# A change to a kernel

A Trainium2 kernel in Tile for eight cores. Each change is traced through the code before it is run; then its result is given, and at the end why.

## The inputs

From the reference program:

~~~python
kernel_name = 'mk_seq_postln_d1_jaxref_r4_46268c'
~~~

The reference program's inputs, by name, type and shape, before any split over the cores:

~~~text
L0_attn_x: bfloat16 [1, 4096, 256]
L0_attn_W_attn: bfloat16 [256, 768]
L0_attn_b_attn: bfloat16 [768]
L0_attn_W_proj: bfloat16 [256, 256]
L0_attn_b_proj: bfloat16 [256]
L0_ffn_w1_w: bfloat16 [1024, 256]
L0_ffn_w1_s: bfloat16 [1024]
L0_ffn_w2_w: bfloat16 [1024, 256]
L0_ffn_w2_s: bfloat16 [1024]
L0_ffn_h1_w: bfloat16 [1024, 1024]
L0_ffn_h1_s: bfloat16 [1024]
L0_ffn_h2_w: bfloat16 [1024, 1024]
L0_ffn_h2_s: bfloat16 [1024]
L0_ffn_w3_w: bfloat16 [256, 1024]
L0_ffn_w3_s: bfloat16 [256]
~~~

## The kernel

This version passes the check below. Lines that stand in the diff are not repeated here, as marked.

~~~python
import ml_dtypes
import numpy as np
import concourse.bass as bass
import concourse.tile as tile
from concourse import mybir
BF = mybir.dt.bfloat16
F32 = mybir.dt.float32
ACT = mybir.ActivationFunctionType
ALU = mybir.AluOpType
T, C, H, D, HID = 4096, 256, 16, 16, 1024
NR = 8
# ... lines 12 to 88 stand in the diff
        tc.tile_pool(name="small", bufs=4) as small,
        tc.tile_pool(name="pp", bufs=3) as ppool,
        tc.tile_pool(name="sps", bufs=3, space=bass.MemoryType.PSUM) as sps,
        tc.tile_pool(name="accps", bufs=1, space=bass.MemoryType.PSUM) as accps,
# ... lines 93 to 109 stand in the diff
        QT = per.tile([128, 4, 512], BF, name="QT")
        V = per.tile([128, 32, 16, 18], BF, name="V")
        yT = per.tile([128, 4, 512], BF, name="yT")
        z32 = per.tile([128, 4, 256], F32, name="z32")
        zT = per.tile([128, 2, 512], BF, name="zT")
        w1T = per.tile([128, 2, HID], BF, name="w1T")
        w2T = per.tile([128, 2, HID], BF, name="w2T")
# ... lines 117 to 272 stand in the diff
            ve = small.tile([128, 1], F32, name="ve")
            rstd = small.tile([128, 1], F32, name="rstd")
            nc.vector.bn_stats(st[:], r)
            nc.vector.bn_aggr(mv[:], st[:])
            nc.vector.tensor_scalar(out=ve[:], in0=mv[:, 1:2], scalar1=1e-5, scalar2=None, op0=ALU.add)
            nc.gpsimd.tensor_tensor(out=rstd[:], in0=ve[:], in1=mhalf[:], op=ALU.pow)
            return mv, rstd
        def u_proj(c):
            def f():
                ps = genps.tile([128, 256], F32, name="psk", tag="gen")
                for g in range(4):
                    nc.tensor.matmul(
                        ps[:], lhsT=yT[:, g, 128 * c : 128 * c + 128], rhs=wp[:, g, :], start=(g == 0), stop=(g == 3)
                    )
                r = rot.tile([128, 256], F32, name="r1", tag="r1")
                nc.vector.tensor_tensor(out=r[:], in0=ps[:], in1=xown[:, c, :], op=ALU.add)
                mv, rstd = layernorm_stats(r[:])
                nc.vector.tensor_scalar(
                    out=z32[:, c, :], in0=r[:], scalar1=mv[:, 0:1], scalar2=rstd[:, 0:1], op0=ALU.subtract, op1=ALU.mult
                )
# ... lines 293 to 299 stand in the diff
                ps = genps.tile([128, 2, 128], BF, name="psx", tag="gen")
# ... lines 301 to 307 stand in the diff
            g2 = rot.tile([128, 8, 384], BF, name="g2", tag="fb", bufs=2)
            pre = rot.tile([128, 8, 384], F32, name="pre", tag="wn_h", bufs=1)
            units = []
            def ua(o):
                def f():
                    ps = sps.tile([128, 2, 512], F32, name="sc", tag="sc")
                    for q, w in ((0, w1T), (1, w2T)):
                        for k in range(2):
                            nc.tensor.matmul(
                                ps[:, q, 0:n], lhsT=w[:, k, 128 * o : 128 * o + 128], rhs=zT[:, k, t0 : t0 + n],
# ... lines 318 to 342 stand in the diff
                        for k in range(8):
                            nc.tensor.matmul(
# ... lines 345 to 352 stand in the diff
                    lo = 128 * c - t0
                    for k in range(8):
                        nc.tensor.matmul(ps[:], lhsT=g2[:, k, lo : lo + 128], rhs=w3T[:, k, :], start=(k == 0), stop=(k == 7))
                    r = rot.tile([128, 256], F32, name="r1", tag="r1")
                    nc.vector.tensor_tensor(out=r[:], in0=ps[:], in1=z32[:, c, :], op=ALU.add)
                    mv, rstd = layernorm_stats(r[:])
# ... lines 359 to 380 stand in the diff
            for g in range(4):
                ts = _tiles(c, g)
                for i, t in enumerate(ts):
                    seq.append((c, g, t, i == 0, i == len(ts) - 1))
        pt = {}
        accs = {}
# ... lines 387 to 421 stand in the diff
                    )
                    started.add(h)
            if last:
                ysb = rot.tile([128, 128], F32, name="ysb", tag="ysb")
                nc.vector.tensor_copy(ysb[:], acc[:, 128 * g : 128 * g + 128])
                den = rot.tile([128, 128], F32, name="den", tag="den")
                nc.vector.stream_shuffle(den[:], ysb[:], [16] * 32)
                rec = rot.tile([128, 128], F32, name="rec", tag="rec")
                nc.vector.reciprocal(rec[:], den[:])
                nc.vector.tensor_tensor(out=yT[:, g, 128 * c : 128 * c + 128], in0=ysb[:], in1=rec[:], op=ALU.mult)
                if g == 3:
                    bg[:0] = [u_proj(c), u_zT(c)]
        started = set()
        acc = accps.tile([128, 512], F32, name="acc")
# ... lines 436 to 477 stand in the diff
            while j < n:
                for q in (j + 1, j + 2):
# ... lines 480 to 488 stand in the diff
                        pv(q)
                        if seq[q][4] and seq[q][1] == 3 and seq[q][0] == 2:
# ... lines 491 to 506 stand in the diff
                every[:], res[:].rearrange("p b c -> p (b c)"), remote_sem=recv, repeat="R p f -> S p R f"
            )
            cc.wait_inc(recv, 16, acquire=[every[:]])
        ov = out.rearrange("o (b u r) c -> u (o b) r c", b=4, u=128, r=8)
        ev = every[:].rearrange("p r (b c) -> p b r c", b=4)
        for b in range(4):
            (nc.sync if b % 2 else nc.scalar).dma_start(out=ov[:, b], in_=ev[:, b])
~~~

## The check

Each version is built for the chip and then run in the instruction-level simulator with its race detector on. The run must end, and the outputs must be finite and agree with the reference within bounds. A version can fail by a data race, a semaphore race, a deadlock, NaN or inf, wrong values, a read of memory that it has not written, or a refusal by the build. The simulator fills memory that was never written with NaN and refuses most reads of bytes that still belong to an earlier tile. Tile gives a tile its slot at its first write; tiles of one tag take their slots in the order in which the code first writes them, while other ready work may be reordered; a deadlock over slots is found when the kernel is built.

## Change 1, to the kernel above

~~~diff
--- before.py
+++ after.py
@@ -12,77 +12,90 @@
 NEG = -30000.0
 def input_shard_spec() -> dict[str, tuple]:
     return {}
-def _np_bf(a):
-    return np.asarray(a, dtype=np.float32).astype(ml_dtypes.bfloat16)
 def _consts():
-    ident = np.eye(128)
-    onehot = np.zeros((128, 16))
-    for s in range(4):
-        onehot[32 * s + np.arange(16), np.arange(16)] = 1
-    mask = np.zeros((NR, 128, 128))
-    p = np.arange(128)
+    mask = np.zeros((NR, 128, 16))
+    p = np.arange(128)[:, None]
     for r in range(NR):
-        for s in range(4):
-            for w in range(16):
-                mask[r, 32 * s + w, :] = np.where(p > 8 * w + r, NEG, 0.0)
+        mask[r] = np.where(p > 8 * np.arange(16)[None, :] + r, 0.0, 1.0)
     j = np.arange(512)
-    posk = np.stack([(j >> 4) << 4, j & 15, np.ones(512)])
-    posq = np.zeros((NR, 3, 512))
-    u = np.arange(512)
-    for r in range(NR):
-        i = 8 * u + r
-        posq[r] = np.stack([(i >> 4) << 4, i & 15, np.ones(512)])
-    ek = np.zeros((3, 8, 4, 128))
-    eq = np.zeros((3, 4, 128))
+    i0 = 8 * np.arange(512)
+    augk = np.zeros((128, 4, 512))
+    augq = np.zeros((128, 4, 512))
+    kc = np.zeros((128, 8, 4))
+    qc = np.zeros((NR, 128, 4))
     for g in range(4):
         for s in range(4):
             slope = 2.0 ** -(4 * g + s + 1)
             b = 32 * s + 16
-            ek[0, :, g, b] = slope
-            ek[2, :, g, b] = slope * 512 * np.arange(8)
-            ek[1, :, g, b + 1] = slope
-            ek[2, :, g, b + 2] = 1
-            ek[2, :, g, b + 3] = 1
-            eq[2, g, b] = 4
-            eq[2, g, b + 1] = 4
-            eq[0, g, b + 2] = -4 * slope
-            eq[1, g, b + 3] = -4 * slope
-    return dict(ident=ident, onehot=onehot, mask=mask, posk=posk, posq=posq, ek=ek, eq=eq)
-def _segments(c, h):
-    segs = []
-    for t in range(8):
-        segs.append((8 * c + t, 16 * t, 128, True))
-    full = [(kb, 0, 128, False) for kb in range(8 * c)]
-    return full + segs
-def _banks(c, h):
+            augk[b, g] = slope * ((j >> 4) << 4)
+            kc[b, :, g] = slope * 512 * np.arange(8)
+            augk[b + 1, g] = slope * (j & 15)
+            augk[b + 2 : b + 4, g] = 1
+            augq[b : b + 2, g] = 1
+            augq[b + 2, g] = -slope * ((i0 >> 4) << 4)
+            augq[b + 3, g] = -slope * (i0 & 15)
+            qc[:, b + 3, g] = -slope * np.arange(NR)
+    f32 = dict(kc=kc.astype(np.float32), qc=qc.astype(np.float32))
+    bf = dict(ident=np.eye(128), mask=mask, augk=augk, augq=augq)
+    bf = {k: np.asarray(v, dtype=np.float32).astype(ml_dtypes.bfloat16) for k, v in bf.items()}
+    return bf | f32
+WIN = [None] * 16
+def _head_banks(c, h):
+    w = WIN[h]
+    items = []
+    for kb in range(8 * c + 8):
+        a = max(0, 16 * (kb - 8 * c))
+        b = 128 if w is None else min(128, 16 * (kb - 8 * c) + 16 + w // 8)
+        if b > a:
+            items.append((kb, a, b))
+    wide = [x for x in items if x[0] < 8 * c]
+    diag = {kb - 8 * c: (kb, a, b) for kb, a, b in items if kb >= 8 * c}
+    order = (0, 1, 7, 2, 6, 3, 5, 4) if w is None else range(8)
     banks, cur, n = [], [], 0
-    for kb, a, b, diag in _segments(c, h):
-        while a < b:
-            if n == 512:
-                banks.append((h, cur, n))
-                cur, n = [], 0
-            w = min(b - a, 512 - n)
-            cur.append((kb, a, a + w, diag, n))
-            n += w
-            a += w
-            diag = False
-    if n:
-        banks.append((h, cur, n))
-    return banks
+    for kb, a, b in wide + [diag[t] for t in order]:
+        if n + b - a > 512:
+            banks.append((h, cur, n))
+            cur, n = [], 0
+        cur.append((kb, a, b, n))
+        n += b - a
+    banks.append((h, cur, n))
+    return [(h, segs, n, [o for kb, a, b, o in segs if kb >= 8 * c]) for h, segs, n in banks]
+def _runs(offs):
+    offs = sorted(offs)
+    runs = []
+    while offs:
+        best = [offs[0]]
+        for o in offs[1:]:
+            st = o - offs[0]
+            r = [offs[0]]
+            while r[-1] + st in offs:
+                r.append(r[-1] + st)
+            if len(r) > len(best):
+                best = r
+        runs.append((best[0], best[1] - best[0] if len(best) > 1 else 16, len(best)))
+        offs = [o for o in offs if o not in best]
+    return runs
 def _tiles(c, g):
-    per = [_banks(c, 4 * g + s) for s in range(4)]
+    per = [_head_banks(c, 4 * g + s) for s in range(4)]
     order = []
     for k in range(max(map(len, per))):
         for s in range(4):
             if k < len(per[s]):
                 order.append(per[s][k])
-    order.sort(key=lambda b: b[2] != 512)
+    order.sort(key=lambda b: -b[2])
     return [order[i : i + 2] for i in range(0, len(order), 2)]
 def kernel(tc: tile.TileContext, ins: dict, outs: list) -> None:
     nc = tc.nc
+    def bass_strided(p, bi, nb, o, st, ct):
+        if o + st * ct <= 512:
+            v = p[:, bi : bi + nb, o : o + st * ct]
+            return v.rearrange("p b (k s) -> p b k s", s=st)[:, :, :, 0:16]
+        lo = 512 - st * ct
+        v = p[:, bi : bi + nb, lo:512]
+        return v.rearrange("p b (k s) -> p b k s", s=st)[:, :, :, o - lo : o - lo + 16]
     x = ins["L0_attn_x"]
     out = outs[0]
-    cst = {k: nc.inline_tensor(_np_bf(v), name="cst_" + k) for k, v in _consts().items()}
+    cst = {k: nc.inline_tensor(v, name="cst_" + k) for k, v in _consts().items()}
     with (
         tc.tile_pool(name="per", bufs=1) as per,
         tc.tile_pool(name="rot", bufs=2) as rot,
@@ -93,17 +106,20 @@
         tc.tile_pool(name="genps", bufs=1, space=bass.MemoryType.PSUM) as genps,
     ):
         ident = per.tile([128, 128], BF, name="ident")
-        onehot = per.tile([128, 16], BF, name="onehot")
-        mask = per.tile([128, 128], BF, name="mask")
-        posk = per.tile([128, 512], BF, name="posk")
-        posq = per.tile([128, 512], BF, name="posq")
-        ek = per.tile([128, 8, 4, 128], BF, name="ek")
-        eq = per.tile([128, 4, 128], BF, name="eq")
+        mask = per.tile([128, 16], BF, name="mask")
+        augk = per.tile([128, 4, 512], BF, name="augk")
+        augq = per.tile([128, 4, 512], BF, name="augq")
+        kct = per.tile([128, 8, 4], F32, name="kct")
+        qct = per.tile([128, 4], F32, name="qct")
+        kc = per.tile([128, 8, 4], F32, name="kc")
+        qc = per.tile([128, 4], F32, name="qc")
+        bcol = per.tile([128, 12], BF, name="bcol")
+        bprow = per.tile([1, 256], BF, name="bprow")
+        cprow = per.tile([1, 256], BF, name="cprow")
         wa = per.tile([128, 2, 768], BF, name="wa")
         wq = per.tile([128, 2, 16, 32], BF, name="wq")
         wk = per.tile([128, 2, 16, 32], BF, name="wk")
         wp = per.tile([128, 4, 256], BF, name="wp")
-        bvb = per.tile([128, 256], BF, name="bvb")
         xown = per.tile([128, 4, 256], BF, name="xown")
         xownT = per.tile([128, 2, 512], BF, name="xownT")
         KT = per.tile([128, 4, T], BF, name="KT")
@@ -117,156 +133,134 @@
         h1T = per.tile([128, 8, HID], BF, name="h1T")
         h2T = per.tile([128, 8, HID], BF, name="h2T")
         w3T = per.tile([128, 8, C], BF, name="w3T")
+        ws = per.tile([128, 4, 8], BF, name="ws")
+        wsf = per.tile([128, 3, 8], F32, name="wsf")
+        s3b = per.tile([128, 256], BF, name="s3b")
         res = per.tile([128, 4, 256], BF, name="res")
-        eps = per.tile([128, 1], F32, name="eps")
         mhalf = per.tile([128, 1], F32, name="mhalf")
         pid = nc.sync.partition_id()
-        xnat = []
-        for ch in range(4):
-            xn = rot.tile([128, 8, 256], BF, name="xn", tag="xn")
-            xnat.append(xn)
+        xs = x.rearrange("o t c -> (o t) c")
+        xTs = {}
+        def load_xT(sc):
+            xTs[sc] = rot.tile([128, 2, 512], BF, name="xT", tag="xT", bufs=8)
+            nc.sync.dma_start_transpose(out=xTs[sc][:], in_=xs[512 * sc : 512 * sc + 512, :])
         wattn = ins["L0_attn_W_attn"]
-        def load_x(ch, eng, halves=2):
-            xv = x.rearrange("o (k p) c -> p (o k) c", p=128)
-            hw = 8 // halves
-            for q in range(halves):
-                eng.dma_start(
-                    out=xnat[ch][:, q * hw : q * hw + hw, :],
-                    in_=xv[:, 8 * ch + q * hw : 8 * ch + q * hw + hw, :],
-                )
-        load_x(0, nc.sync)
+        battn = ins["L0_attn_b_attn"]
         nc.scalar.dma_start(out=wa[:], in_=wattn.rearrange("(k p) n -> p k n", p=128))
-        nc.scalar.dma_start(out=ident[:], in_=cst["ident"][:, :])
+        load_xT(0)
         xr = x.rearrange("o (b u r) c -> (o r) u b c", b=4, u=128, r=8)
         nc.sync.dma_start(out=xown[:], in_=xr[bass.ds(pid, 1)].rearrange("o u b c -> (o u) b c"))
-        nc.gpsimd.memset(posk[:], 0.0)
-        nc.gpsimd.memset(posq[:], 0.0)
-        nc.vector.memset(ek[:], 0.0)
-        nc.gpsimd.memset(eq[:], 0.0)
+        nc.scalar.dma_start(out=augk[:, 0:2], in_=cst["augk"][:, 0:2, :])
+        load_xT(1)
+        nc.scalar.dma_start(out=kct[:], in_=cst["kc"][:, :, :])
+        nc.scalar.dma_start(out=augq[:], in_=cst["augq"][:, :, :])
+        nc.sync.dma_start(out=qct[:], in_=cst["qc"][bass.ds(pid, 1)].rearrange("o p c -> (o p) c"))
+        nc.sync.dma_start(out=mask[:], in_=cst["mask"][bass.ds(pid, 1)].rearrange("o p c -> (o p) c"))
+        nc.scalar.dma_start(out=augk[:, 2:4], in_=cst["augk"][:, 2:4, :])
+        nc.scalar.dma_start(out=ident[:], in_=cst["ident"][:, :])
+        nc.vector.memset(wk[:], 0.0)
         nc.vector.memset(wq[:], 0.0)
-        nc.vector.memset(wk[:], 0.0)
+        nc.vector.memset(bcol[:], 0.0)
+        bview = battn.rearrange("(t g s d) -> s d (t g)", t=3, g=4, s=4)
+        for s in range(4):
+            nc.gpsimd.dma_start(out=bcol[32 * s : 32 * s + 16, :], in_=bview[s])
+        nc.gpsimd.memset(V[:, :, :, 16:17], 1.0)
         nc.gpsimd.memset(wp[:], 0.0)
-        nc.vector.memset(eps[:], 1e-5)
         nc.vector.memset(mhalf[:], -0.5)
-        nc.scalar.dma_start(out=posk[0:3, :], in_=cst["posk"][:, :])
-        nc.scalar.dma_start(out=ek[0:3], in_=cst["ek"][:, :, :, :])
-        nc.scalar.dma_start(out=eq[0:3], in_=cst["eq"][:, :, :])
-        nc.sync.dma_start(out=posq[0:3, :], in_=cst["posq"][bass.ds(pid, 1)].rearrange("o p c -> (o p) c"))
-        nc.sync.dma_start(out=mask[:], in_=cst["mask"][bass.ds(pid, 1)].rearrange("o p c -> (o p) c"))
-        nc.scalar.dma_start(out=onehot[:], in_=cst["onehot"][:, :])
-        battn = ins["L0_attn_b_attn"]
-        nc.gpsimd.dma_start(
-            out=eq[2:3].rearrange("o g (s d) -> o (g s) d", s=4)[:, :, 0:16],
-            in_=battn[0:256].rearrange("(o h d) -> o h d", o=1, d=16),
-        )
+        wav = wa[:].rearrange("p k (t h d) -> p k t h d", t=3, d=16)
+        for k in range(2):
+            nc.vector.tensor_copy(wk[:, k, :, 0:16], wav[:, k, 1])
+        for k in range(2):
+            nc.vector.tensor_scalar(out=wq[:, k, :, 0:16], in0=wav[:, k, 0], scalar1=0.25, scalar2=None, op0=ALU.mult)
         for sc in range(8):
-            nc.gpsimd.dma_start(
-                out=ek[2:3, sc].rearrange("o g (s d) -> o (g s) d", s=4)[:, :, 0:16],
-                in_=battn[256:512].rearrange("(o h d) -> o h d", o=1, d=16),
-            )
-        nc.gpsimd.dma_start(out=bvb[:], in_=battn[512:768].rearrange("(o n) -> o n", o=1).partition_broadcast(128) if False else battn[512:768].rearrange("(o n) -> o n", o=1).to_broadcast([128, 256]))
+            nc.vector.tensor_tensor(out=kc[:, sc, :], in0=kct[:, sc, :], in1=bcol[:, 4:8], op=ALU.add)
+        nc.vector.scalar_tensor_tensor(out=qc[:], in0=bcol[:, 0:4], scalar=0.25, in1=qct[:], op0=ALU.mult, op1=ALU.add)
         wproj = ins["L0_attn_W_proj"].rearrange("(g s d) n -> s d g n", g=4, s=4)
         for s in range(4):
             nc.gpsimd.dma_start(out=wp[32 * s : 32 * s + 16], in_=wproj[s])
-        nc.gpsimd.dma_start(out=wp[16:17, 0, :], in_=ins["L0_attn_b_proj"].rearrange("(o n) -> o n", o=1))
-        for ch in range(4):
-            nc.gpsimd.memset(V[:, 8 * ch : 8 * ch + 8], 0.0)
-            nc.gpsimd.memset(V[:, 8 * ch : 8 * ch + 8, :, 16:17], 1.0)
-        wav = wa[:].rearrange("p k (t h d) -> p k t h d", t=3, d=16)
-        for k in range(2):
-            nc.vector.tensor_copy(wk[:, k, :, 0:16], wav[:, k, 1])
-            nc.vector.tensor_copy(wq[:, k, :, 0:16], wav[:, k, 0])
-        wn = {}
-        for nm, key, nt, wd in (("w1", "w1", 8, 256), ("w2", "w2", 8, 256), ("h1", "h1", 8, 1024), ("h2", "h2", 8, 1024), ("w3", "w3", 2, 1024)):
-            wn[nm] = rot.tile([128, nt, wd], BF, name="wn_" + nm, tag="wn_h" if wd == 1024 and nt == 8 else "wn_s", bufs=1 if wd == 1024 and nt == 8 else 3)
-            wn[nm + "s"] = small.tile([128, nt], BF, name="ws_" + nm, tag="ws", bufs=5)
-            wn[nm + "f"] = small.tile([128, nt], F32, name="wf_" + nm, tag="wf", bufs=5)
-        def load_w(nm):
-            nc.sync.dma_start(out=wn[nm][:], in_=ins["L0_ffn_%s_w" % nm].rearrange("(t p) i -> p t i", p=128))
-            nc.sync.dma_start(out=wn[nm + "s"][:], in_=ins["L0_ffn_%s_s" % nm].rearrange("(t p) -> p t", p=128))
-        def scale_w(nm):
-            nt = 2 if nm == "w3" else 8
-            nc.vector.tensor_scalar(
-                out=wn[nm + "f"][:], in0=wn[nm + "s"][:], scalar1=0.5 if nm == "w2" else 1.0, scalar2=None, op0=ALU.mult
-            )
-            for t in range(nt):
-                nc.gpsimd.tensor_scalar(
-                    out=wn[nm][:, t, :], in0=wn[nm][:, t, :], scalar1=wn[nm + "f"][:, t : t + 1], scalar2=1.0,
-                    op0=ALU.mult, op1=ALU.mult,
-                )
-        xTs = {}
-        def u_xT(sc):
+        nc.gpsimd.dma_start(out=bprow[:], in_=ins["L0_attn_b_proj"].rearrange("(o n) -> o n", o=1))
+        for q, nm in enumerate(("w1", "w2", "h1", "h2")):
+            nc.gpsimd.dma_start(out=ws[:, q, :], in_=ins["L0_ffn_%s_s" % nm].rearrange("(t p) -> p t", p=128))
+        nc.gpsimd.dma_start(
+            out=s3b[:], in_=ins["L0_ffn_w3_s"].rearrange("(o n) -> o n", o=1).to_broadcast([128, 256])
+        )
+        xownr = x.rearrange("o (q r) c -> (o r) q c", r=8)
+        nc.sync.dma_start_transpose(out=xownT[:], in_=xownr[bass.ds(pid, 1)].rearrange("o q c -> (o q) c"))
+        for sc in range(2, 8):
+            load_xT(sc)
+        for nm, dst in (("w1", w1T), ("w2", w2T), ("h1", h1T), ("h2", h2T), ("w3", w3T)):
+            wsrc = ins["L0_ffn_%s_w" % nm]
+            rows = wsrc.shape[0]
+            st = 512 if rows > 512 else rows
+            for q in range(0, rows, st):
+                nc.sync.dma_start_transpose(out=dst[:, :, q : q + st], in_=wsrc[q : q + st, :])
+        wkv = wk[:].rearrange("p k h d -> p k (h d)")
+        wqv = wq[:].rearrange("p k h d -> p k (h d)")
+        def u_K(sc, gp):
             def f():
-                ch, hf = divmod(sc, 2)
-                ps = genps.tile([128, 2, 512], BF, name="psx", tag="gen")
-                for k in range(2):
-                    for b in range(4):
-                        nc.tensor.transpose(
-                            ps[:, k, 128 * b : 128 * b + 128], xnat[ch][:, 4 * hf + b, 128 * k : 128 * k + 128], ident[:]
-                        )
-                xTs[sc] = rot.tile([128, 2, 512], BF, name="xT", tag="xT", bufs=2)
-                nc.vector.tensor_copy(xTs[sc][:], ps[:])
-            return f
-        def u_K(sc, g):
-            def f():
-                ps = genps.tile([128, 512], F32, name="psk", tag="gen")
-                wkv = wk[:].rearrange("p k h d -> p k (h d)")
-                for k in range(2):
-                    nc.tensor.matmul(
-                        ps[:], lhsT=wkv[:, k, 128 * g : 128 * g + 128], rhs=xTs[sc][:, k, :],
-                        start=(k == 0), stop=False,
-                    )
-                nc.tensor.matmul(ps[:], lhsT=ek[:, sc, g, :], rhs=posk[:], start=False, stop=True)
-                nc.vector.tensor_copy(KT[:, g, 512 * sc : 512 * sc + 512], ps[:])
-            return f
-        def u_V(kb2):
-            def f():
-                ps = genps.tile([128, 2, 256], F32, name="psv", tag="gen")
-                for b in range(2):
+                ps = sps.tile([128, 2, 512], F32, name="sc", tag="sc")
+                for q in range(2):
+                    g = 2 * gp + q
                     for k in range(2):
                         nc.tensor.matmul(
-                            ps[:, b, :], lhsT=xTs[kb2 // 4][:, k, 128 * ((kb2 + b) % 4) : 128 * ((kb2 + b) % 4) + 128], rhs=wa[:, k, 512:768],
+                            ps[:, q, :], lhsT=wkv[:, k, 128 * g : 128 * g + 128], rhs=xTs[sc][:, k, :],
                             start=(k == 0), stop=(k == 1),
                         )
-                for b in range(2):
-                    nc.vector.tensor_tensor(
-                        out=V[:, kb2 + b, :, 0:16], in0=ps[:, b].rearrange("p (h d) -> p h d", d=16),
-                        in1=bvb[:].rearrange("p (h d) -> p h d", d=16), op=ALU.add,
-                    )
-            return f
-        def u_xownT():
-            ps = genps.tile([128, 2, 512], BF, name="psx", tag="gen")
-            for k in range(2):
+                for q in range(2):
+                    g = 2 * gp + q
+                    nc.vector.scalar_tensor_tensor(
+                        out=KT[:, g, 512 * sc : 512 * sc + 512], in0=ps[:, q, :], scalar=kc[:, sc, g : g + 1],
+                        in1=augk[:, g, :], op0=ALU.add, op1=ALU.add,
+                    )
+            return 0.86, f
+        def u_V(sc, on_act=False):
+            def f():
+                ps = sps.tile([128, 4, 256], F32, name="scv", tag="sc")
                 for b in range(4):
-                    nc.tensor.transpose(ps[:, k, 128 * b : 128 * b + 128], xown[:, b, 128 * k : 128 * k + 128], ident[:])
-            nc.vector.tensor_copy(xownT[:], ps[:])
-        def u_Q(g):
+                    for k in range(2):
+                        nc.tensor.matmul(
+                            ps[:, b, :], lhsT=xTs[sc][:, k, 128 * b : 128 * b + 128], rhs=wa[:, k, 512:768],
+                            start=(k == 0), stop=(k == 1),
+                        )
+                dst = V[:, 4 * sc : 4 * sc + 4, :, 0:16]
+                src = ps[:].rearrange("p b (h d) -> p b h d", d=16)
+                if on_act:
+                    nc.scalar.copy(out=dst, in_=src)
+                else:
+                    nc.vector.tensor_copy(dst, src)
+            return 0.86, f
+        def u_Q(gp):
             def f():
-                ps = genps.tile([128, 512], F32, name="psk", tag="gen")
-                wqv = wq[:].rearrange("p k h d -> p k (h d)")
-                for k in range(2):
-                    nc.tensor.matmul(
-                        ps[:], lhsT=wqv[:, k, 128 * g : 128 * g + 128], rhs=xownT[:, k, :], start=(k == 0), stop=False
-                    )
-                nc.tensor.matmul(ps[:], lhsT=eq[:, g, :], rhs=posq[:], start=False, stop=True)
-                nc.vector.tensor_scalar(out=QT[:, g, :], in0=ps[:], scalar1=0.25, scalar2=None, op0=ALU.mult)
-            return f
-        def u_wT(nm, dst, it, o0):
-            def f():
-                nt = min(8, 2 if nm == "w3" else 8)
-                ps = genps.tile([128, 8, 128], BF, name="psx", tag="gen")
-                if nm == "w3":
-                    for a in range(4):
-                        for o in range(2):
-                            nc.tensor.transpose(
-                                ps[:, 2 * a + o, :], wn[nm][:, o, 128 * (it + a) : 128 * (it + a) + 128], ident[:]
-                            )
-                    nc.vector.tensor_copy(dst[:, it : it + 4, :].rearrange("p a c -> p (a c)"), ps[:].rearrange("p a c -> p (a c)"))
-                else:
-                    for o in range(8):
-                        nc.tensor.transpose(ps[:, o, :], wn[nm][:, o, 128 * it : 128 * it + 128], ident[:])
-                    nc.vector.tensor_copy(dst[:, it, :], ps[:].rearrange("p a c -> p (a c)"))
-            return f
+                ps = sps.tile([128, 2, 512], F32, name="sc", tag="sc")
+                for q in range(2):
+                    g = 2 * gp + q
+                    for k in range(2):
+                        nc.tensor.matmul(
+                            ps[:, q, :], lhsT=wqv[:, k, 128 * g : 128 * g + 128], rhs=xownT[:, k, :],
+                            start=(k == 0), stop=(k == 1),
+                        )
+                for q in range(2):
+                    g = 2 * gp + q
+                    nc.vector.scalar_tensor_tensor(
+                        out=QT[:, g, :], in0=ps[:, q, :], scalar=qc[:, g : g + 1], in1=augq[:, g, :],
+                        op0=ALU.add, op1=ALU.add,
+                    )
+            return 0.86, f
+        def u_consts():
+            ps = genps.tile([128, 256], F32, name="psk", tag="gen")
+            for g in range(4):
+                nc.tensor.matmul(ps[0:1, :], lhsT=bcol[:, 8 + g : 9 + g], rhs=wp[:, g, :], start=(g == 0), stop=(g == 3))
+            nc.vector.tensor_tensor(out=cprow[:], in0=ps[0:1, :], in1=bprow[:], op=ALU.add)
+            nc.gpsimd.dma_start(out=wp[16:17, 0, :], in_=cprow[:])
+            nc.vector.tensor_scalar(out=s1h[:], in0=ws[:, 0, :], scalar1=0.5, scalar2=None, op0=ALU.mult)
+            nc.vector.scalar_tensor_tensor(
+                out=wsf[:, 0, :], in0=ws[:, 0, :], scalar=0.5, in1=ws[:, 1, :], op0=ALU.mult, op1=ALU.mult
+            )
+            nc.vector.tensor_copy(wsf[:, 1:3, :], ws[:, 2:4, :])
+        def u_w3():
+            for k in range(8):
+                nc.vector.tensor_tensor(out=w3T[:, k, :], in0=w3T[:, k, :], in1=s3b[:], op=ALU.mult)
+        s1h = per.tile([128, 8], F32, name="s1h")
         def layernorm_stats(r):
             st = small.tile([128, 6], F32, name="st")
             mv = small.tile([128, 2], F32, name="mv")
@@ -293,7 +287,7 @@
                 zb = rot.tile([128, 256], BF, name="zb", tag="zb")
                 nc.vector.tensor_copy(zb[:], z32[:, c, :])
                 zbs[c] = zb
-            return f
+            return 0.45, f
         zbs = {}
         def u_zT(c):
             def f():
@@ -301,7 +295,7 @@
                 for k in range(2):
                     nc.tensor.transpose(ps[:, k, :], zbs[c][:, 128 * k : 128 * k + 128], ident[:])
                 nc.vector.tensor_copy(zT[:, :, 128 * c : 128 * c + 128], ps[:])
-            return f
+            return 0.2, f
         def ffn_units(t0, n, tailmode):
             hb = rot.tile([128, 8, 384], BF, name="hb", tag="fb", bufs=2)
             g1 = rot.tile([128, 8, 384], BF, name="g1", tag="fb", bufs=2)
@@ -318,25 +312,30 @@
                                 start=(k == 0), stop=(k == 1),
                             )
                     th = rot.tile([128, 384], F32, name="th", tag="th")
-                    nc.scalar.activation(th[:, :n], ps[:, 0, 0:n], ACT.Tanh, scale=0.5)
+                    nc.scalar.activation(th[:, :n], ps[:, 0, 0:n], ACT.Tanh, scale=s1h[:, o : o + 1])
                     a = rot.tile([128, 384], F32, name="a", tag="a")
                     nc.vector.scalar_tensor_tensor(
                         out=a[:, :n], in0=th[:, :n], scalar=1.0, in1=ps[:, 0, 0:n], op0=ALU.add, op1=ALU.mult
                     )
-                    nc.vector.tensor_tensor(out=hb[:, o, :n], in0=a[:, :n], in1=ps[:, 1, 0:n], op=ALU.mult)
-                return f
-            def ub(w, src, dst, o):
+                    nc.vector.scalar_tensor_tensor(
+                        out=hb[:, o, :n], in0=a[:, :n], scalar=wsf[:, 0, o : o + 1], in1=ps[:, 1, 0:n],
+                        op0=ALU.mult, op1=ALU.mult,
+                    )
+                return 4 * n / 2400.0 + 0.02, f
+            def ub(li, w, src, dst, o):
                 def f():
                     ps = genps.tile([128, 512], F32, name="psk", tag="gen")
                     for k in range(8):
                         nc.tensor.matmul(
                             ps[:, 0:n], lhsT=w[:, k, 128 * o : 128 * o + 128], rhs=src[:, k, :n], start=(k == 0), stop=(k == 7)
                         )
-                    nc.vector.tensor_copy(pre[:, o, :n], ps[:, 0:n])
+                    nc.vector.tensor_scalar(
+                        out=pre[:, o, :n], in0=ps[:, 0:n], scalar1=wsf[:, li, o : o + 1], scalar2=None, op0=ALU.mult
+                    )
                     if o == 7:
                         nc.scalar.activation(dst[:, :, :n], pre[:, :, :n], ACT.Gelu)
-                return f
-            def ub_tail(w, src, dst, o4):
+                return 8 * n / 2400.0 + 0.04, f
+            def ub_tail(li, w, src, dst, o4):
                 def f():
                     ps = sps.tile([128, 4, 128], F32, name="sct", tag="sc")
                     for o in range(4):
@@ -345,8 +344,11 @@
                                 ps[:, o, :], lhsT=w[:, k, 128 * (o4 + o) : 128 * (o4 + o) + 128], rhs=src[:, k, :n],
                                 start=(k == 0), stop=(k == 7),
                             )
-                    nc.scalar.activation(dst[:, o4 : o4 + 4, :n], ps[:], ACT.Gelu)
-                return f
+                    for o in range(4):
+                        nc.scalar.activation(
+                            dst[:, o4 + o, :n], ps[:, o, :], ACT.Gelu, scale=wsf[:, li, o4 + o : o4 + o + 1]
+                        )
+                return 1.8, f
             def uc(c):
                 def f():
                     ps = genps.tile([128, 256], F32, name="psk", tag="gen")
@@ -359,22 +361,20 @@
                     nc.vector.tensor_scalar(
                         out=res[:, c, :], in0=r[:], scalar1=mv[:, 0:1], scalar2=rstd[:, 0:1], op0=ALU.subtract, op1=ALU.mult
                     )
-                return f
+                return 0.9, f
             units += [ua(o) for o in range(8)]
             if tailmode:
-                units += [ub_tail(h1T, hb, g1, o) for o in (0, 4)]
-                units += [ub_tail(h2T, g1, g2, o) for o in (0, 4)]
+                units += [ub_tail(1, h1T, hb, g1, o) for o in (0, 4)]
+                units += [ub_tail(2, h2T, g1, g2, o) for o in (0, 4)]
             else:
-                units += [ub(h1T, hb, g1, o) for o in range(8)]
-                units += [ub(h2T, g1, g2, o) for o in range(8)]
+                units += [ub(1, h1T, hb, g1, o) for o in range(8)]
+                units += [ub(2, h2T, g1, g2, o) for o in range(8)]
             units += [uc(c) for c in range(t0 // 128, (t0 + n) // 128)]
             return units
         def kv_units(ch):
             us = []
             for sc in (2 * ch, 2 * ch + 1):
-                us.append(u_xT(sc))
-                us += [u_K(sc, g) for g in range(4)]
-                us += [u_V(4 * sc), u_V(4 * sc + 2)]
+                us += [u_K(sc, 0), u_K(sc, 1), u_V(sc)]
             return us
         seq = []
         for c in range(4):
@@ -387,35 +387,46 @@
         def qk(i):
             c, g, banks, _, _ = seq[i]
             ps = sps.tile([128, 2, 512], F32, name="sc", tag="sc")
-            for bi, (h, segs, n) in enumerate(banks):
+            for bi, (h, segs, n, _) in enumerate(banks):
                 s = 32 * (h % 4)
-                for kb, a, b, diag, off in segs:
+                for kb, a, b, off in segs:
                     nc.tensor.matmul(
                         ps[:, bi, off : off + b - a], lhsT=KT[s : s + 32, g, 128 * kb : 128 * kb + 128],
-                        rhs=QT[s : s + 32, g, 128 * c + a : 128 * c + b], start=True, stop=not diag, tile_position=(s, 0),
+                        rhs=QT[s : s + 32, g, 128 * c + a : 128 * c + b], start=True, stop=True, tile_position=(s, 0),
                         skip_group_check=True,
                     )
-                    if diag:
-                        nc.tensor.matmul(
-                            ps[:, bi, off : off + 16], lhsT=mask[s : s + 32, :], rhs=onehot[s : s + 32, :],
-                            start=False, stop=True, tile_position=(s, 0), skip_group_check=True,
-                        )
             p = ppool.tile([128, 2, 512], BF, name="p", tag="p")
-            n0, n1 = banks[0][2], banks[1][2]
+            n0 = banks[0][2]
+            n1 = banks[1][2] if len(banks) > 1 else 0
             if n0 == n1:
                 nc.scalar.activation(p[:, :, 0:n0], ps[:, :, 0:n0], ACT.Exp)
+            elif n0 == 512 and n1:
+                pf, sf = p[:].rearrange("p b n -> p (b n)"), ps[:].rearrange("p b n -> p (b n)")
+                nc.scalar.activation(pf[:, 0 : n0 + n1], sf[:, 0 : n0 + n1], ACT.Exp)
             else:
                 nc.scalar.activation(p[:, 0, 0:n0], ps[:, 0, 0:n0], ACT.Exp)
-                nc.scalar.activation(p[:, 1, 0:n1], ps[:, 1, 0:n1], ACT.Exp)
+                if n1:
+                    nc.scalar.activation(p[:, 1, 0:n1], ps[:, 1, 0:n1], ACT.Exp)
+            same = len(banks) > 1 and banks[0][3] == banks[1][3]
+            for bi in (0,) if same else range(len(banks)):
+                nb = 2 if same else 1
+                for o, st, ct in _runs(banks[bi][3]):
+                    m = mask[:].unsqueeze(1).unsqueeze(1).to_broadcast([128, nb, ct, 16])
+                    pv_ = p[:, bi : bi + nb, o : o + 16] if ct == 1 else None
+                    if ct == 1:
+                        pv_ = p[:, bi : bi + nb, o : o + 16].unsqueeze(2)
+                    else:
+                        pv_ = bass_strided(p, bi, nb, o, st, ct)
+                    nc.gpsimd.tensor_tensor(out=pv_, in0=pv_, in1=m, op=ALU.mult)
             pt[i] = p
         def pv(i):
             c, g, banks, first, last = seq[i]
             if first:
                 started.clear()
             p = pt.pop(i)
-            for bi, (h, segs, n) in enumerate(banks):
+            for bi, (h, segs, n, _) in enumerate(banks):
                 s = 32 * (h % 4)
-                for kb, a, b, diag, off in segs:
+                for kb, a, b, off in segs:
                     nc.tensor.matmul(
                         acc[s : s + 17, 128 * g + a : 128 * g + b], lhsT=V[:, kb, h, 0:17], rhs=p[:, bi, off : off + b - a],
                         start=h not in started, stop=True, tile_position=(0, s), skip_group_check=True,
@@ -436,42 +447,23 @@
         nc.vector.memset(acc[:], 0.0)
         bg = []
         with tc.manual_schedule(engines={mybir.EngineType.PE, mybir.EngineType.Activation}):
-            for u in kv_units(0)[:7]:
-                u()
-            u_xownT()
-            for g in range(4):
-                u_Q(g)()
-            for u in kv_units(0)[7:]:
-                u()
-            load_x(1, nc.sync)
-            for nm in ("w1", "w2", "h1"):
-                load_w(nm)
-            load_x(2, nc.sync)
+            k00, k01, v0, k10, k11, v1 = kv_units(0)
+            for u in (k00, k10, u_Q(0)):
+                u[1]()
+            bg += [k01, k11, u_Q(1)]
+            early = list(bg)
+            qk0_then = (u_V(0, True), u_V(1, True))
             n = len(seq)
-            nt_chunk = {c: [i for i in range(n) if seq[i][0] == c] for c in range(4)}
-            wt = {1: [], 2: []}
-            for nm, dst in (("w1", w1T), ("w2", w2T)):
-                wt[1] += [u_wT(nm, dst, it, 0) for it in range(2)]
-            wt[1] += [u_wT("h1", h1T, it, 0) for it in range(8)]
-            wt[2] += [u_wT("h2", h2T, it, 0) for it in range(8)]
-            wt[2] += [u_wT("w3", w3T, it, 0) for it in (0, 4)]
             def start_chunk(c):
                 if c < 3:
                     bg.extend(kv_units(c + 1))
                 if c == 0:
-                    pass
-                if c == 1:
-                    for nm in ("w1", "w2", "h1"):
-                        scale_w(nm)
-                    load_x(3, nc.sync)
-                    load_w("h2")
-                    load_w("w3")
-                    bg.extend(wt[1])
+                    bg.append((0.3, u_consts))
                 if c == 2:
-                    scale_w("h2")
-                    scale_w("w3")
-                    bg.extend(wt[2])
+                    bg.append((0.0, u_w3))
             qk(0)
+            for u in qk0_then:
+                u[1]()
             cur_chunk = 0
             start_chunk(0)
             j = 0
@@ -480,9 +472,11 @@
                     if q < n:
                         if seq[q][0] != cur_chunk:
                             while bg:
-                                bg.pop(0)()
+                                bg.pop(0)[1]()
                             cur_chunk = seq[q][0]
                             start_chunk(cur_chunk)
+                        while seq[q][:2] == (0, 2) and any(u in bg for u in early):
+                            bg.pop(0)[1]()
                         qk(q)
                 for q in (j, j + 1):
                     if q < n:
@@ -491,16 +485,17 @@
                             bg.extend(ffn_units(0, 384, False))
                 left = len([i for i in range(j + 2, n) if seq[i][0] == cur_chunk])
                 steps = max(1, (left + 1) // 2)
-                k = -(-len(bg) // steps)
-                for _ in range(k):
-                    if bg:
-                        bg.pop(0)()
+                budget = max(0.5, sum(u[0] for u in bg) / steps)
+                while bg and budget > 0.2:
+                    cst_, f = bg.pop(0)
+                    budget -= cst_
+                    f()
                 j += 2
             while bg:
-                bg.pop(0)()
+                bg.pop(0)[1]()
             for u in ffn_units(384, 128, True):
-                u()
-        every = rot.tile([128, 8, 1024], BF, name="every", tag="wn_h", bufs=1)
+                u[1]()
+        every = rot.tile([128, 8, 1024], BF, name="every", tag="every", bufs=1)
         with tc.collective(replica_groups=[list(range(8))], shared_outs=[every[:]], sems=1) as cc:
             (recv,) = cc.sems
             cc.remote_dma_broadcast_einops(
~~~

### Trace

1. Hunks in order.
 - Constants: `mask` becomes 0/1 `[8,128,16]`; `augk`, `augq`, `kc`, `qc` replace the position tables; banks are rebuilt by `_head_banks`, `_runs`, `_tiles`.
 - Tiles: `bcol`, `bprow`, `cprow`, `ws`, `wsf`, `s3b`, `s1h` arrive; `posk`, `ek`, `bvb`, `xn`, `wn_*` and `eps` go; tag `xT` gets 8 slots.
 - Loads: DMA transposes on `nc.sync` replace TensorE transposes of x and the weights.
 - Projections: `u_K`, `u_V`, `u_Q` use tag `sc`; `u_consts` and `u_w3` are new.
 - FFN: weight scales move into activations and evacuations.
 - `qk`: the mask is a GpSimd multiply on `p`.
 - Main loop: cost budget and `early`; `every` gets its own tag.

2. Banks for c=0. With `WIN` all None, widths are 128-16t. Order (0,1,7,2,6,3,5,4) gives running totals 128, 240, 256, 352, 384, 464, 512; t=4 (64 columns) opens a second bank. For c=3 the 24 wide blocks fill six banks exactly, and the diagonal again takes 512 + 64. No segment crosses a bank. Each group has 4(2c+1) banks of 512 and 4 of 64; sorting leaves pairs of equal size at the same k, so `n0 == n1` always and `len(banks)` is 2. The unequal branches never run.

3. Do mask strides hit the right columns? Offsets are [0,128,240,256,352,384,464]. `_runs` picks 0,128,256,384 as (0,128,4), then 240,352,464 as (240,112,3). The first satisfies 0+512 <= 512 and takes columns 0:16 of each 128. The second gives 576 > 512, so `lo` = 176, three spans of 112, slice 64:80, hence 240, 352, 464. The 64-column bank gives (0,16,1), the `ct == 1` path. All lie in columns that Exp wrote. Operands are SBUF with three free dims, which GpSimd may take; `ps` is not touched by it.

4. Is the mask right, and can unmasked Exp overflow? Key 1024c+128t+p against query 1024c+128t+8w+r gives `p > 8w + r` → 0.0, matching the removed condition. Future distance is at most 127 and the largest slope 0.5, so the ALiBi part reaches 63.5, about 4e27 after Exp. That is finite in bf16, and times 0 it is 0. No NaN arises.

5. ALiBi rows. K row b is slope·(multiple of 16) plus `kc` slope·512·sc, row b+1 slope·(j & 15), with Q ones. Q rows b+2, b+3 hold -slope·((i0>>4)<<4) and -slope·((i0 & 15)+r); i0 & 15 is 0 or 8 and r <= 7, so there is no carry. Values have at most eight significant bits, exact in bf16. Columns 16:32 of `wk`/`wq` are memset to 0, so the PSUM adds nothing there. The 0.25 moves into `wq` and the bias: `scalar=0.25` on `bcol[:, 0:4]`.

6. `bcol` columns are (t g): q 0:4, k 4:8, v 8:12; rows 32s..32s+15 by DMA, the rest by `memset(bcol[:], 0.0)`. The V bias is dropped from `u_V`; weights sum to 1, so b_v·W_proj may be added after normalisation. `u_consts` forms it with `lhsT=bcol[:, 8+g : 9+g]`, adds `bprow`, and writes `wp[16:17, 0, :]`. yT row 16 is den/den = 1, so it enters once. Is it issued before `u_proj(0)`? Chunk 0 has 16 tiles; at j=14, the step before `qk(16)` drains whatever is still in `bg`, so `u_consts` is issued there at the latest, before `pv(15)` inserts `u_proj(0)`. Closed by `while bg: bg.pop(0)[1]()`.

7. V lost its zero memset. `pv` reads `V[:, kb, h, 0:17]`; 0:16 come from `u_V`, 16 from the memset to 1.0. Column 17 is never read. `u_V(0)` and `u_V(1)` are called after `qk(0)` and before `pv(0)`; those cover kb 0..7.

8. KT/QT groups 2 and 3 at chunk 0: `k01`, `k11`, `u_Q(1)` sit in `bg`. The first q with `(0, 2)` is 8; the budget pops issue them at j=0 and j=2, and the `while ... any(u in bg for u in early)` loop would pop any still left before `qk(8)`. Chunk c+1's K and V are drained at the boundary at the latest.

9. PSUM: `sps` 3 × 2 banks, `acc` 1, `genps` 1: eight. `scv` `[128,4,256]` F32 is 4096 bytes, the same slot. Two groups in one `scv` bank run one after the other; the later start clears bits, not data, as the Trainium skill's page on PSUM states. In `qk` each bank belongs to one head, so one row tile writes it. In `acc`, a head's first matmul covers a=0..128 with start; the later ones accumulate or stay within those columns, and heads lie in separate quadrants.

10. Could slots deadlock? `k00`, `k10`, `u_Q(0)` take three `sc` slots; `qk(0)` waits for the first evacuation, which needs only `k00`'s matmuls, ahead of `qk(0)` in PE's order, DMAs and VectorE. `u_V(.., True)` follows `qk(0)`'s Exp on ScalarE, in PE's order too. For `p`: p0, p1, p2 live, `pv(0)`, `pv(1)` free two, then p3, p4. The GpSimd multiply waits only on Exp and `mask`. Eight `xT` tiles have eight slots. No cycle appears.

11. SBUF in bytes, padded to 32. `per`: new small items through `cprow` 9856; `wa` to `w3T` 123904 (KT 32768, V 18432, h1T and h2T 32768 included); `ws`, `wsf`, `s3b`, `res`, `mhalf`, `s1h` 2784; sum 136544. `small` 512, `pp` 6144: 143200. `rot`: xT 16384, r1 2048, zb 1024, fb 12288, pre 12288, th 3072, a 3072, ysb/den/rec 3072, every 16384 = 69632. Total 212832 against about 208 KiB. It fits with next to nothing to spare; the earlier version sums to 210848. The Trainium skill says about 208 KiB, so this margin is the thinnest place.

12. DMA transposes. Each is on `nc.sync`, writes SBUF, and needs 2-byte data; `wattn` and x were already loaded to bf16 by HWDGE queues, which cannot cast, so the inputs are bf16. Row counts of 512 or 256 are multiples of 16. `xownT` row q is x row 8q+r, and QT column 128c+u is 8(128c+u)+r, the same row. `w1T[p,k,row]` matches the earlier layout. One stream issues all, so the corruption the skill warns of between streams does not arise; Tile keeps them from the remote sends.

13. FFN scales. Tanh takes `s1h` = 0.5·s1; (tanh+1)·ps0 times 0.5·s1·s2 times ps1 is silu(s1·ps0)·s2·ps1. Only one PSUM input per VectorE instruction. `wsf` 1 and 2 scale h1 and h2 per output channel; `ub_tail` passes them as `scale`. `u_w3` multiplies `w3T` by `s3b` along the output column and is drained before chunk 3, ahead of any `uc`. `wsf` and `s1h` are written in chunk 0.

14. Tail: `pre` in tailmode is never written, so it takes no slot; `every` in its own slot removes a wait on `pre`, and the receive wait with `acquire=[every[:]]` remains. `zT` for chunks 0..2 precedes `ua`, since `bg[:0]` is set before `bg.extend(ffn_units(...))`.

15. Weighing. No ordering, value or read fault was found. The riskiest new access is the strided in-place multiply on `p`, closed by `v[:, :, :, o - lo : o - lo + 16]`. What is left is refusal by the build, over the SBUF total or the three-dimensional transpose outputs. The forecast is a pass.

Verdict before the run: it passes the check (chance of passing: 77 in 100).

### Result

The version passed the check.

## Why change 1 passed

A near version read memory that it had not written, or went out of bounds:

~~~text
concourse.bass_interp.WorkerFailure: Worker process crashed during simulation: 1 (exit code 1), 2 (exit code 1), 3 (exit code 1), 4 (exit code 1), 5 (exit code 1), 6 (exit code 1), 7 (exit code 1), 8 (exit code 1)
Worker 1 raised RuntimeError: Attempt to read data for sbuf tensor V_134 (id: 25) accessed memory that's partially uninitialized
(The other workers' errors are in this exception's `raised`, and on stderr.)
~~~

From that version to this one:

~~~diff
--- before.py
+++ after.py
@@ -258,4 +258,5 @@
             )
             nc.vector.tensor_copy(wsf[:, 1:3, :], ws[:, 2:4, :])
+        def u_w3():
             for k in range(8):
                 nc.vector.tensor_tensor(out=w3T[:, k, :], in0=w3T[:, k, :], in1=s3b[:], op=ALU.mult)
@@ -450,12 +451,18 @@
             for u in (k00, k10, u_Q(0)):
                 u[1]()
-            bg += [u_V(0, True), u_V(1, True), k01, k11, u_Q(1)]
+            bg += [k01, k11, u_Q(1)]
+            early = list(bg)
+            qk0_then = (u_V(0, True), u_V(1, True))
             n = len(seq)
             def start_chunk(c):
                 if c < 3:
                     bg.extend(kv_units(c + 1))
-                if c == 1:
+                if c == 0:
                     bg.append((0.3, u_consts))
+                if c == 2:
+                    bg.append((0.0, u_w3))
             qk(0)
+            for u in qk0_then:
+                u[1]()
             cur_chunk = 0
             start_chunk(0)
@@ -469,4 +476,6 @@
                             cur_chunk = seq[q][0]
                             start_chunk(cur_chunk)
+                        while seq[q][:2] == (0, 2) and any(u in bg for u in early):
+                            bg.pop(0)[1]()
                         qk(q)
                 for q in (j, j + 1):
~~~

It could most easily have broken at the first read of `V`. After `qk(0)` the loop at j=0 calls `qk(1)` and `qk(2)`, then `pv(0)` and `pv(1)`; the first background pop comes only afterwards. `pv` reads `V[:, kb, h, 0:17]`, and the change removed the zero memset of `V`, leaving only column 16 set to 1.0. Columns 0:16 therefore need `u_V` to be issued first. This version keeps `qk0_then = (u_V(0, True), u_V(1, True))` and runs it right after `qk(0)`, so kb 0..7, all that chunk 0 reads, are written before `pv(0)`.

The near version put both `u_V` units at the head of `bg`, where nothing pops them before `pv(0)`. The message names `V_134` as "partially uninitialized", which fits: column 16 written, 0:16 not. It does not name the reading instruction, but the matmul in `pv` is the only code that reads `V`, and `pv(0)` is its first call. The other lines that differ (the split-off `u_w3`, the earlier `u_consts`, the `early` drain) do not touch `V`. The rule, a read must follow a write in the order issued, comes from the code and the message.

The trace in hindsight. The forecast was right. Step 7 decided it: it noted the lost memset, the 0:17 read and that `u_V(0)` and `u_V(1)` come "after `qk(0)` and before `pv(0)`". Step 15 ranked the strided multiply as riskiest, whereas the near run failed at `V`. The counts hold on recount: 16 tiles in chunk 0, runs (0,128,4) and (240,112,3), eight PSUM banks and 212832 bytes. Step 12 infers bf16 inputs from the earlier queues. The pass settles, for the build, the SBUF total and the transpose outputs; a chip was not run.

To carry over. When a change removes a buffer's zero fill and moves its producers into a background queue, walk the loop to the first consumer and check that each producer is called before it, not merely queued.
